# Gated linear attention and a top-1 expert feed-forward over two sequences

A Trainium2 kernel in raw Bass, and a series of changes to it. Each change is traced through the code, then its result is given.

The kernel processes two sequences in 512-token steps, with a prologue, a hardware loop of paired `tick` calls and two closing ticks; each tick runs attention and experts for one batch and, except in the last, projects tokens of the other. `pe` does the transposes and matmuls, with most float32 operands split into a high and a low float32r part; `act`, `dve` and `pool` do biases, table functions, splits, masks and normalisation, and `sp` issues nearly all the DMAs. Each engine replays the same `schedule` through `Counts`, which gives every marked instruction a number on its engine's semaphore and turns each name in `after` into a wait for that number, skipping names without a mark and counts already waited for. Transposes and all matmul results but those of `scores` and `attend` rotate over three `ring` banks. Weights are staged in buffers that later hold activations, and `loop` opens with a drain on each compute engine and waits on all four engine counts.

## The inputs

The reference program's inputs, by name, type and shape:

~~~text
L0_attn_x: float32 [2, 2048, 256]
L0_attn_Wq: float32 [256, 256]
L0_attn_bq: float32 [256]
L0_attn_Wk: float32 [256, 256]
L0_attn_bk: float32 [256]
L0_attn_Wv: float32 [256, 256]
L0_attn_bv: float32 [256]
L0_attn_Wu: float32 [256, 256]
L0_attn_bu: float32 [256]
L0_attn_Wo: float32 [256, 256]
L0_attn_bo: float32 [256]
L0_attn_scale: float32 [256]
L0_ffn_Wg: float32 [8, 256]
L0_ffn_ln_scale: float32 [8, 256]
L0_ffn_ln_bias: float32 [8, 256]
L0_ffn_W1: float32 [8, 256, 64]
L0_ffn_b1: float32 [8, 64]
L0_ffn_W2: float32 [8, 64, 256]
L0_ffn_b2: float32 [8, 256]
~~~

## The kernel

This version passes the check below.

~~~python
import concourse.bass as bass
from concourse import mybir
from contextlib import ExitStack
F32 = mybir.dt.float32
F32R = mybir.dt.float32r
BF16 = mybir.dt.bfloat16
ALU = mybir.AluOpType
ACT = mybir.ActivationFunctionType
AX = mybir.AxisListType
B, T, D = 2, 2048, 256
HEADS, DH = 8, 32
NE, HE = 8, 64
NE_LO = 32
P = 128
CH = 4
NT = CH * P
STEPS = B * T // NT
KT = D // P
HPG = P // DH
MT = NE * HE // P
LN_EPS = 1e-5
RMS_EPS = 1e-8
OFF = -1e30
ENGINES = ("pe", "act", "dve", "pool")
class Counts:
    def __init__(self, me, eng, sems, body=None):
        self.me, self.eng, self.sems, self.body = me, eng, sems, body
        self.count = {n: 0 for n in sems}
        self.start = {n: 0 for n in sems}
        self.marks = {}
        self.i = None
        self.waited = {}
        self.scaled = {}
    def value(self, sem, count):
        if self.i is None:
            return count
        return self.scaled[sem] + (self.start[sem] + count)
    def wait(self, *names, apart=False):
        issued = False
        for name in names:
            if name not in self.marks:
                continue
            sem, count = self.marks[name]
            if self.me and count > self.waited.get(sem, -10 ** 9):
                self.waited[sem] = count
                if self.i is not None or count > 0:
                    self.eng.wait_ge(self.sems[sem], self.value(sem, count))
                    issued = True
                    if self.me == "sp" and self.i is not None:
                        self.eng.sem_inc(self.apart["sp"], 1)
        if apart and issued and self.me != "sp" and self.i is not None:
            self.eng.sem_inc(self.apart[self.me], 1)
    def op(self, who, issue, after=(), mark=None, apart=False):
        ins = None
        if who == self.me:
            self.wait(*after, apart=apart)
            ins = issue(self.eng)
        if mark:
            if ins is not None:
                ins.then_inc(self.sems[who], 1)
            self.count[who] += 1
            self.marks[mark] = (who, self.count[who])
    def dma(self, who, sem, issue, after=(), n=1):
        if who == self.me:
            self.wait(*after, apart=True)
            for ins in issue(self.eng):
                ins.then_inc(self.sems[sem], 16)
        self.count[sem] += 16 * n
        self.marks[sem] = (sem, self.count[sem])
    def loop(self, times, body):
        per = {n: self.body["count"][n] if self.body else 0 for n in self.sems}
        if self.me in ENGINES:
            self.eng.drain().then_inc(self.sems[self.me], per[self.me])
        for n in self.sems:
            if n not in ENGINES and per[n] and self.me == "sp":
                self.eng.sem_inc(self.sems[n], per[n])
            self.count[n] += per[n]
            if n in ENGINES and self.me:
                self.eng.wait_ge(self.sems[n], self.count[n])
        self.start, before = dict(self.count), dict(self.count)
        self.count = {n: 0 for n in self.sems}
        if self.body:
            self.marks = {name: (sem, count - per[sem]) for name, (sem, count) in self.body["marks"].items()}
        if self.me:
            with self.eng.Fori(0, times) as i:
                self.i, self.waited = i, {}
                self.scaled = {n: self.eng.snap(i * per[n]) if per[n] else 0 for n in self.uses}
                body()
        else:
            body()
            self.found = {"count": dict(self.count), "marks": dict(self.marks)}
            per = self.count
        self.i, self.waited = None, {}
        last = {n: before[n] + (times - 1) * per[n] for n in self.sems}
        self.marks = {name: (sem, count + last[sem]) for name, (sem, count) in self.marks.items()}
        self.count = {n: before[n] + times * per[n] for n in self.sems}
def build(nc, ins, out):
    ctx = ExitStack()
    with ctx:
        def sb(name, shape, dt=F32):
            return ctx.enter_context(nc.sbuf_tensor(name, shape, dt))
        def bank(name):
            return ctx.enter_context(nc.psum_tensor(name, [P, 512], F32))
        ident = sb("ident", [P, P])
        causal = sb("causal", [P, HPG, P])
        diag = sb("diag", [P, KT, P])
        ones = sb("ones", [P, P])
        half_pow = sb("half_pow", [P, CH])
        inv_half_pow = sb("inv_half_pow", [P, CH])
        rank = sb("rank", [P, CH, NE])
        expert_off = sb("expert_off", [P, NE, HE], BF16)
        w_hi = sb("w_hi", [P, KT, 4, D], F32R)
        w_lo = sb("w_lo", [P, KT, 4, D], F32R)
        wo_hi = sb("wo_hi", [P, KT, D], F32R)
        wo_lo = sb("wo_lo", [P, KT, D], F32R)
        w1_hi = sb("w1_hi", [P, KT, NE * HE], F32R)
        w1_lo = sb("w1_lo", [P, KT, NE * HE], F32R)
        w2_hi = sb("w2_hi", [P, MT, D], F32R)
        w2_lo = sb("w2_lo", [P, MT, D], F32R)
        wg = sb("wg", [P, KT, P], F32R)
        b2 = sb("b2", [P, D], F32R)
        cols = sb("cols", [P, 16 + 3 * KT * NE])
        vecs = cols[:, 0:16]
        ln_cols = cols[:, 16:16 + 2 * KT * NE].rearrange("p (w k e) -> p w k e", w=2, k=KT)
        wg_cols = cols[:, 16 + 2 * KT * NE:].rearrange("p (k e) -> p k e", k=KT)
        h_bias = sb("h_bias", [P, MT])
        x_in = [sb(f"x_in{b}", [P, CH, D]) for b in (0, 1)]
        xn = sb("xn", [P, CH, D])
        xn_hi = sb("xn_hi", [P, KT, NT], F32R)
        xn_lo = sb("xn_lo", [P, KT, NT], F32R)
        xh_hi = sb("xh_hi", [P, KT, NT], F32R)
        xh_lo = sb("xh_lo", [P, KT, NT], F32R)
        pre = [sb(f"pre{j}", [P, NT]) for j in (0, 1)]
        act_out = [sb(f"act_out{j}", [P, NT]) for j in (0, 1)]
        kT = [sb(f"kT{b}", [P, KT, NT]) for b in (0, 1)]
        qT = [sb(f"qT{b}", [P, KT, NT]) for b in (0, 1)]
        uT = [sb(f"uT{b}", [P, KT, NT]) for b in (0, 1)]
        vT = sb("vT", [P, KT, NT])
        q_heads = sb("q_heads", [P, KT, HPG, NT])
        k_tok = sb("k_tok", [P, CH, D])
        v_tok = sb("v_tok", [P, CH, D])
        energy = [sb(f"energy{c}", [P, KT, 512]) for c in (0, 1)]
        state = [sb(f"state{b}", [P, D]) for b in (0, 1)]
        kv_new = sb("kv_new", [P, D])
        g = sb("g", [P, KT, NT])
        g_hi = sb("g_hi", [P, KT, NT], F32R)
        g_lo = sb("g_lo", [P, KT, NT], F32R)
        h = [sb(f"h{j}", [P, NT]) for j in (0, 1)]
        h_hi = sb("h_hi", [P, MT, NT], F32R)
        h_lo = sb("h_lo", [P, MT, NT], F32R)
        ya = sb("ya", [P, KT, NT])
        yf = sb("yf", [P, KT, NT])
        sq = ya
        x_res = sb("x_res", [P, CH, D])
        o = sb("o", [P, CH, D])
        off_T = [sb(f"off_T{b}", [P, NT], BF16) for b in (0, 1)]
        on_T = [sb(f"on_T{b}", [P, NT], F32R) for b in (0, 1)]
        logit_T = sb("logit_T", [P, NT])
        onehot = sb("onehot", [P, CH, P])
        logit = sb("logit", [P, CH, NE])
        hit = sb("hit", [P, CH, NE])
        top = sb("top", [P, CH])
        win = sb("win", [P, CH])
        ssq = sb("ssq", [P, NT])
        stats = [sb(f"stats{j}", [P, CH, 6]) for j in (0, 1)]
        mv = [sb(f"mv{j}", [P, CH, 2]) for j in (0, 1)]
        eps_var = [sb(f"eps_var{j}", [P, CH]) for j in (0, 1)]
        neg_mean = [sb(f"neg_mean{j}", [P, CH]) for j in (0, 1)]
        rstd = [sb(f"rstd{j}", [P, CH]) for j in (0, 1)]
        shift = [sb(f"shift{j}", [P, CH]) for j in (0, 1)]
        ms = sb("ms", [P, CH])
        rms = sb("rms", [P, CH])
        rinv = sb("rinv", [P, CH])
        w_raw = {"k": energy[0][:, 0, :], "v": energy[0][:, 1, :], "q": energy[1][:, 0, :], "u": energy[1][:, 1, :]}
        w1_raw, w2_raw = x_res[:, :, :].rearrange("p c d -> p (c d)"), g[:, :, :].rearrange("p k n -> p (k n)")
        wo_raw, b2_raw = o[:, 0:KT, :].rearrange("p c d -> p (c d)"), kv_new
        w1_sc, wo_sc = yf[:, :, :], h[0]
        ring = [bank(f"ring{r}") for r in range(3)]
        e_bank = [bank(f"energy_bank{t}") for t in range(KT)]
        o_bank = [bank(f"att_bank{t}") for t in range(KT)]
        kv_bank = bank("kv_bank")
        dma_sems = ["w_k", "w_v", "w_q", "w_u", "w_o", "w_1", "w_2", "w_small", "x_even", "x_odd", "heads",
                    "res", "store"]
        sems = {n: ctx.enter_context(nc.semaphore(f"s_{n}")) for n in list(ENGINES) + dma_sems}
        apart = {n: ctx.enter_context(nc.semaphore(f"s_apart_{n}")) for n in ("dve", "pool", "sp")}
        x_steps = ins["x"].rearrange("b (i c p) d -> i b p c d", c=CH, p=P)
        out_steps = out.rearrange("b (i c p) d -> i b p c d", c=CH, p=P)
        def f32(ap):
            return ap.bitcast(F32)
        def schedule(c):
            op, dma = c.op, c.dma
            turn = [0]
            def next_bank():
                r = turn[0] % len(ring)
                turn[0] += 1
                return ring[r], f"ring{r} free"
            def split(dst_hi, dst_lo, src, after, free, name, who="dve"):
                op("act", lambda e: e.activation(dst_hi, src, ACT.Copy), after=after, mark=f"{name} hi")
                op(who, lambda e: e.tensor_tensor(dst_lo, src, f32(dst_hi), ALU.subtract),
                   after=(f"{name} hi",), mark=f"{name} split")
                if free:
                    c.marks[free] = c.marks[f"{name} split"]
            def load_x(i, b):
                dma("sp", ("x_even", "x_odd")[b], lambda e: [e.dma_start(x_in[b][:, :, :], x_steps[i, b])],
                    after=(f"xh{b} transposed",))
            def norm(b, j, src, dst, src_ready, dst_free, who, meanwhile=lambda: None):
                def stat(e):
                    for k in range(CH):
                        last = e.bn_stats(stats[j][:, k, :], src[:, k, :])
                    return last
                op("dve", stat, after=src_ready, mark=f"stats{j}")
                def aggr(e):
                    for k in range(CH):
                        last = e.bn_aggr(mv[j][:, k, :], stats[j][:, k, :])
                    return last
                op("dve", aggr, after=(f"stats{j}", f"norm{j} scalars"), mark=f"mv{j}", apart=True)
                op("pool", lambda e: e.tensor_scalar(eps_var[j][:, :], mv[j][:, :, 1], LN_EPS, 1.0, ALU.add, ALU.mult),
                   after=(f"mv{j}",), mark=f"eps_var{j}", apart=True)
                op("pool", lambda e: e.tensor_scalar(neg_mean[j][:, :], mv[j][:, :, 0], -1.0, 1.0, ALU.mult, ALU.mult),
                   mark=f"neg_mean{j}")
                op("pool", lambda e: e.tensor_tensor(rstd[j][:, :], eps_var[j][:, :], inv_half_pow[:, :], ALU.pow),
                   after=(f"eps_var{j}",), mark=f"rstd{j}")
                op("pool", lambda e: e.tensor_tensor(shift[j][:, :], neg_mean[j][:, :], rstd[j][:, :], ALU.mult),
                   after=(f"rstd{j}", f"neg_mean{j}"), mark=f"norm{j} scalars")
                meanwhile()
                def apply(e):
                    for k in range(CH):
                        last = e.tensor_scalar(dst[:, k, :], src[:, k, :], rstd[j][:, k:k + 1], shift[j][:, k:k + 1],
                                               ALU.mult, ALU.add)
                    return last
                op(who, apply, after=(f"norm{j} scalars",) + dst_free, mark=f"norm{j} done", apart=(who == "pool"))
            def norm_x(b, who="pool", **meanwhile):
                norm(b, 0, x_in[b], xn, (("x_even", "x_odd")[b],), ("xn transposed",), who, **meanwhile)
            def norm_again(b, who="pool"):
                norm(b, 1, xn, x_in[b], ("norm0 done",), (), who)
                c.marks[f"xh{b} ready"] = c.marks["norm1 done"]
            def transpose_tokens(src, t, name, ready, done=None):
                bk, free = next_bank()
                def go(e):
                    for k in range(CH):
                        last = e.transpose(bk[:, k * P:(k + 1) * P], src[:, k, t * P:(t + 1) * P], ident[:, :])
                    return last
                op("pe", go, after=(ready, free), mark=name)
                return bk, free
            def transpose_xn(t):
                bk, free = transpose_tokens(xn, t, f"xn T{t}", "norm0 done")
                c.marks["xn transposed"] = c.marks[f"xn T{t}"]
                split(xn_hi[:, t, :], xn_lo[:, t, :], bk[:, :], (f"xn T{t}", "projected"), free, f"xnT{t}")
            def transpose_xh(b, t):
                bk, free = transpose_tokens(x_in[b], t, f"xh T{t}", f"xh{b} ready")
                c.marks[f"xh{b} transposed"] = c.marks[f"xh T{t}"]
                split(xh_hi[:, t, :], xh_lo[:, t, :], bk[:, :], (f"xh T{t}", "hidden products"), free, f"xhT{t}")
            def products(bk, passes, first=True, last=True):
                def go(e):
                    for n, (w, x) in enumerate(passes):
                        ins_ = e.matmul(bk, w, x, start=(n == 0), stop=(n == len(passes) - 1))
                    return ins_
                return go
            def three(w_h, w_l, x_h, x_l, tiles):
                out_ = []
                for k in range(tiles):
                    out_ += [(w_h(k), x_h(k)), (w_h(k), x_l(k)), (w_l(k), x_h(k))]
                return out_
            def project(b, what, t, weight=()):
                wi = "kvqu".index(what)
                j = t
                bk, free = next_bank()
                name = f"{what}{t}"
                rows = slice(t * P, (t + 1) * P)
                op("pe", products(bk[:, :], three(lambda k: w_hi[:, k, wi, rows], lambda k: w_lo[:, k, wi, rows],
                                                  lambda k: xn_hi[:, k, :], lambda k: xn_lo[:, k, :], KT)),
                   after=("xnT0 split", "xnT1 split", free) + weight, mark=f"{name} product")
                c.marks["projected"] = c.marks[f"{name} product"]
                op("act", lambda e: e.activation(pre[j][:, :], bk[:, :], ACT.Identity,
                                                 bias=vecs[:, 2 * wi + t:2 * wi + t + 1]),
                   after=(f"{name} product", f"pre{j} used") + weight, mark=f"{name} pre")
                c.marks[free] = c.marks[f"{name} pre"]
                dst = {"k": kT[b], "v": vT, "q": qT[b], "u": uT[b]}[what]
                if what in "kq":
                    op("act", lambda e: e.activation(act_out[j][:, :], pre[j][:, :], ACT.Exp),
                       after=(f"{name} pre",), mark=f"{name} exp")
                    op("dve", lambda e: e.tensor_scalar(pre[j][:, :], pre[j][:, :], -1.0, -1.0, ALU.add, ALU.max),
                       after=(f"{name} exp",), mark=f"{name} linear")
                    op("dve", lambda e: e.scalar_tensor_tensor(dst[:, t, :], act_out[j][:, :], 1.0, pre[j][:, :],
                                                               ALU.min, ALU.add),
                       after=(f"{name} linear",) + ((f"heads",) if what == "q" else ()), mark=f"{name} ready{b}")
                else:
                    op("act", lambda e: e.activation(act_out[j][:, :], pre[j][:, :], ACT.Tanh, scale=0.5),
                       after=(f"{name} pre",), mark=f"{name} tanh")
                    op("dve", lambda e: e.scalar_tensor_tensor(dst[:, t, :], act_out[j][:, :], 1.0, pre[j][:, :],
                                                               ALU.add, ALU.mult),
                       after=(f"{name} tanh",) + (("v in tokens",) if what == "v" else ()), mark=f"{name} ready{b}")
                c.marks[f"pre{j} used"] = c.marks[f"{name} ready{b}"]
            def spread_heads(b, after=()):
                def go(e):
                    return [e.dma_start(q_heads[DH * n:DH * (n + 1), :, n, :], qT[b][DH * n:DH * (n + 1), :, :])
                            for n in range(HPG)]
                dma("sp", "heads", go, after=(f"q0 ready{b}", f"q1 ready{b}", "scores") + after, n=HPG)
            def gate_logits(weight=()):
                bk, free = next_bank()
                op("pe", products(bk[:, :], [(wg[:, k, :], x[:, k, :]) for k in range(KT) for x in (xn_hi, xn_lo)]),
                   after=("xnT0 split", "xnT1 split", free) + weight, mark="logits")
                c.marks["projected"] = c.marks["logits"]
                op("act", lambda e: e.activation(logit_T[:, :], bk[:, :], ACT.Copy),
                   after=("logits", "logits in tokens"), mark="logit_T")
                c.marks[free] = c.marks["logit_T"]
            def choose_expert():
                bk, free = next_bank()
                parts = bk[:, :].rearrange("p (c n) -> p c n", c=CH)
                lt = logit[:, :, :]
                def go(e):
                    for k in range(CH):
                        last = e.transpose(bk[:, k * P:(k + 1) * P], logit_T[:, k * P:(k + 1) * P], ident[:, :])
                    return last
                op("pe", go, after=("logit_T", free), mark="logits in tokens")
                wide = [P, CH, NE]
                op("dve", lambda e: e.tensor_copy(lt, parts[:, :, NE_LO:NE_LO + NE]), after=("logits in tokens",),
                   mark="logit lo")
                op("dve", lambda e: e.tensor_tensor(lt, parts[:, :, 0:NE], lt, ALU.add), after=("logit lo",),
                   mark="logit")
                c.marks[free] = c.marks["logit"]
                op("dve", lambda e: e.tensor_reduce(top[:, :], lt, AX.X, ALU.max), after=("logit",), mark="top")
                op("dve", lambda e: e.tensor_tensor(hit[:, :, :], lt, top[:, :].unsqueeze(2).to_broadcast(wide),
                                                    ALU.is_equal), after=("top",), mark="hit")
                op("dve", lambda e: e.tensor_tensor(hit[:, :, :], hit[:, :, :], rank[:, :, :], ALU.mult),
                   after=("hit",), mark="ranked")
                op("dve", lambda e: e.tensor_reduce(win[:, :], hit[:, :, :], AX.X, ALU.max), after=("ranked",),
                   mark="win")
                for col in (0, NE_LO):
                    op("dve", lambda e, col=col: e.tensor_tensor(
                        onehot[:, :, col:col + NE], hit[:, :, :], win[:, :].unsqueeze(2).to_broadcast(wide),
                        ALU.is_equal), after=("win", "onehot transposed"), mark="onehot")
            def gate_rows(b):
                bk, free = next_bank()
                def go(e):
                    for k in range(CH):
                        last = e.transpose(bk[:, k * P:(k + 1) * P], onehot[:, k, :], ident[:, :])
                    return last
                op("pe", go, after=("onehot", free), mark="onehot transposed")
                op("dve", lambda e: e.tensor_scalar(off_T[b][0:NE, :], bk[0:NE, :], -1.0, 1.0, ALU.mult, ALU.add),
                   after=("onehot transposed", "hidden products"), mark="off_T")
                op("dve", lambda e: e.tensor_copy(on_T[b][:, :], bk[:, :]),
                   after=(f"expert products{b}",), mark="on_T")
                c.marks[free] = c.marks["on_T"]
            def to_tokens(src, dst, what, half, ready, dst_free):
                bk, free = next_bank()
                def go(e):
                    for k in (0, 1):
                        for t in range(KT):
                            col = k * D + t * P
                            tok = (2 * half + k) * P
                            last = e.transpose(bk[:, col:col + P], src[:, t, tok:tok + P], ident[:, :])
                    return last
                name = f"{what} T{half}"
                op("pe", go, after=ready + (free,), mark=name)
                c.marks[f"{what} in tokens"] = c.marks[name]
                op("act", lambda e: e.activation(dst[:, 2 * half:2 * half + 2, :].rearrange("p c d -> p (c d)"),
                                                 bk[:, :], ACT.Copy), after=(name,) + dst_free,
                   mark=f"{what}_tok{half}")
                c.marks[free] = c.marks[f"{what}_tok{half}"]
            def scores(b, k):
                for t in range(KT):
                    op("pe", lambda e, t=t: e.matmul(
                        e_bank[t][:, :].rearrange("p (h n) -> p h n", h=HPG),
                        kT[b][:, t, k * P:(k + 1) * P], q_heads[:, t, :, k * P:(k + 1) * P], start=True, stop=True),
                       after=("heads", f"k{t} ready{b}", f"energy{t} masked"), mark=f"scores{t}")
                    op("dve", lambda e, t=t: e.tensor_tensor(
                        energy[k % 2][:, t, :], e_bank[t][:, :], causal[:, :, :].rearrange("p h n -> p (h n)"),
                        ALU.mult), after=(f"scores{t}", f"attended{k % 2}"), mark=f"energy{t} masked")
                c.marks["scores"] = c.marks["scores1"]
            def attend(b, k):
                for t in range(KT):
                    def go(e, t=t):
                        tok = slice(k * P, (k + 1) * P)
                        e.matmul(o_bank[t][:, tok], state[b][:, t * P:(t + 1) * P], qT[b][:, t, tok],
                                 start=True, stop=False, skip_group_check=True)
                        for n in range(HPG):
                            last = e.matmul(o_bank[t][DH * n:DH * (n + 1), tok],
                                            v_tok[:, k, t * P + DH * n:t * P + DH * (n + 1)],
                                            energy[k % 2][:, t, P * n:P * (n + 1)],
                                            start=False, stop=True, skip_group_check=True,
                                            tile_position=(0, DH * n))
                        return last
                    op("pe", go, after=(f"energy{t} masked", f"state{b}", "v_tok0", "v_tok1", f"att{t} read"),
                       mark=f"att{t}")
                c.marks[f"attended{k % 2}"] = c.marks["att1"]
                def kv(e):
                    for t in range(KT):
                        cols = slice(t * P, (t + 1) * P)
                        last = e.matmul(kv_bank[:, cols], k_tok[:, k, cols], v_tok[:, k, cols],
                                        start=True, stop=True)
                    return last
                op("pe", kv, after=("k_tok0", "k_tok1", "kv masked"), mark="kv")
                op("dve", lambda e: e.tensor_tensor(kv_new[:, :], kv_bank[:, 0:D],
                                                    diag[:, :, :].rearrange("p t n -> p (t n)"), ALU.mult),
                   after=("kv", f"state{b}"), mark="kv masked")
                op("dve", lambda e: e.tensor_tensor(state[b][:, :], state[b][:, :], kv_new[:, :], ALU.add),
                   after=("kv masked", "att1"), mark=f"state{b}")
            def attention_out(b):
                for t in range(KT):
                    op("act", lambda e, t=t: e.activation(sq[:, t, :], o_bank[t][:, :], ACT.Square),
                       after=(f"att{t}", "ya in tokens"), mark=f"sq{t}")
                    op("dve", lambda e, t=t: e.tensor_tensor(g[:, t, :], o_bank[t][:, :], uT[b][:, t, :], ALU.mult),
                       after=(f"sq{t}", f"u{t} ready{b}", f"g{t} split"), mark=f"g{t}")
                    c.marks[f"att{t} read"] = c.marks[f"g{t}"]
                    if t == KT - 1:
                        op("pool", lambda e: e.tensor_tensor(sq[:, 0, :], sq[:, 0, :], sq[:, 1, :], ALU.add),
                           after=("sq0", "sq1"), mark="sq sum")
                    op("dve", lambda e, t=t: e.tensor_copy(g_hi[:, t, :], g[:, t, :]),
                       after=(f"g{t}", "wo products"), mark=f"g{t} hi")
                    op("pool", lambda e, t=t: e.tensor_tensor(g_lo[:, t, :], g[:, t, :], f32(g_hi[:, t, :]),
                                                              ALU.subtract),
                       after=(f"g{t} hi",), mark=f"g{t} split")
            def sum_squares():
                bk, free = next_bank()
                op("pe", products(bk[:, :], [(ones[:, :], sq[:, 0, :])]),
                   after=("sq sum", free), mark="ssq product")
                op("act", lambda e: e.activation(ssq[:, :], bk[:, :], ACT.Copy),
                   after=("ssq product", "ssq in tokens"), mark="ssq")
                c.marks[free] = c.marks["ssq"]
            def inverse_rms():
                bk, free = next_bank()
                def go(e):
                    for k in range(CH):
                        last = e.transpose(bk[:, k * P:(k + 1) * P], ssq[:, k * P:(k + 1) * P], ident[:, :])
                    return last
                op("pe", go, after=("ssq", free), mark="ssq in tokens")
                op("dve", lambda e: e.tensor_scalar(ms[:, :], bk[:, :].rearrange("p (c n) -> p c n", c=CH)[:, :, 0], 1.0 / D, None, ALU.mult),
                   after=("ssq in tokens",), mark="ms")
                c.marks[free] = c.marks["ms"]
                op("pool", lambda e: e.tensor_tensor(rms[:, :], ms[:, :], half_pow[:, :], ALU.pow),
                   after=("ms",), mark="rms")
                op("pool", lambda e: e.tensor_scalar(rms[:, :], rms[:, :], RMS_EPS, 1.0, ALU.add, ALU.mult),
                   after=("rms",), mark="rms eps", apart=True)
                op("dve", lambda e: e.reciprocal(rinv[:, :], rms[:, :]), after=("rms eps",), mark="rinv")
            def attention_product(t):
                bk, free = next_bank()
                cols = slice(t * P, (t + 1) * P)
                op("pe", products(bk[:, :], three(lambda k: wo_hi[:, k, cols], lambda k: wo_lo[:, k, cols],
                                                  lambda k: g_hi[:, k, :], lambda k: g_lo[:, k, :], KT)),
                   after=("g0 split", "g1 split", free), mark="wo products")
                op("act", lambda e: e.activation(ya[:, t, :], bk[:, :], ACT.Copy),
                   after=("wo products", "ssq product", "ya in tokens"), mark=f"ya{t}")
                c.marks[free] = c.marks[f"ya{t}"]
            def hidden(b, m):
                bk, free = next_bank()
                cols = slice(m * P, (m + 1) * P)
                j = m % 2
                op("pe", products(bk[:, :], three(lambda k: w1_hi[:, k, cols], lambda k: w1_lo[:, k, cols],
                                                  lambda k: xh_hi[:, k, :], lambda k: xh_lo[:, k, :], KT)
                                  + [(expert_off[:, 2 * m:2 * m + 2, :].rearrange("p e j -> p (e j)"),
                                      off_T[b][:, :])]),
                   after=("xhT0 split", "xhT1 split", "off_T", free), mark="hidden products")
                op("act", lambda e: e.activation(h[j][:, :], bk[:, :], ACT.Gelu, bias=h_bias[:, m:m + 1]),
                   after=("hidden products", f"h{j} split"), mark=f"h{j}")
                c.marks[free] = c.marks[f"h{j}"]
                op("dve", lambda e: e.tensor_copy(h_hi[:, m, :], h[j][:, :]),
                   after=(f"h{j}", "expert products"), mark=f"h{j} hi")
                op("pool", lambda e: e.tensor_tensor(h_lo[:, m, :], h[j][:, :], f32(h_hi[:, m, :]), ALU.subtract),
                   after=(f"h{j} hi",), mark=f"h{j} split")
            def expert_product(b, t):
                bk, free = next_bank()
                cols = slice(t * P, (t + 1) * P)
                op("pe", products(bk[:, :], [(b2[:, cols], on_T[b][:, :])]
                                  + three(lambda k: w2_hi[:, k, cols], lambda k: w2_lo[:, k, cols],
                                          lambda k: h_hi[:, k, :], lambda k: h_lo[:, k, :], MT)),
                   after=("on_T", "h0 split", "h1 split", free), mark="expert products")
                c.marks[f"expert products{b}"] = c.marks["expert products"]
                op("act", lambda e: e.activation(yf[:, t, :], bk[:, :], ACT.Identity, bias=vecs[:, 8 + t:9 + t]),
                   after=("expert products", "yf in tokens"), mark=f"yf{t}")
                c.marks[free] = c.marks[f"yf{t}"]
            def load_residual(i, b):
                dma("sp", "res", lambda e: [e.dma_start(x_res[:, :, :], x_steps[i, b])], after=("attention added",))
            def finish(i, b):
                for half in (0, 1):
                    bk, free = next_bank()
                    def tr(src):
                        def go(e):
                            for k in (0, 1):
                                for t in range(KT):
                                    tok = (2 * half + k) * P
                                    last = e.transpose(bk_[:, k * D + t * P:k * D + (t + 1) * P],
                                                       src[:, t, tok:tok + P], ident[:, :])
                            return last
                        return go
                    bk_ = bk
                    op("pe", tr(ya), after=("ya0", "ya1", free), mark="ya in tokens")
                    def add(e):
                        for k in (0, 1):
                            n = 2 * half + k
                            last = e.scalar_tensor_tensor(o[:, n, :], bk[:, k * D:(k + 1) * D], rinv[:, n:n + 1],
                                                          x_res[:, n, :], ALU.mult, ALU.add)
                        return last
                    op("dve", add, after=("ya in tokens", "rinv", "res", "store"), mark="attention added")
                    c.marks[free] = c.marks["attention added"]
                for half in (0, 1):
                    bk, free = next_bank()
                    bk_ = bk
                    op("pe", tr_at(yf, bk, half), after=("yf0", "yf1", free), mark="yf in tokens")
                    both = slice(2 * half, 2 * half + 2)
                    op("dve", lambda e: e.tensor_tensor(o[:, both, :].rearrange("p c d -> p (c d)"),
                                                        o[:, both, :].rearrange("p c d -> p (c d)"), bk[:, :],
                                                        ALU.add),
                       after=("yf in tokens", "attention added"), mark="o")
                    c.marks[free] = c.marks["o"]
                dma("sp", "store", lambda e: [e.dma_start(out_steps[i, b], o[:, :, :])], after=("o",))
            def tr_at(src, bk, half):
                def go(e):
                    for k in (0, 1):
                        for t in range(KT):
                            tok = (2 * half + k) * P
                            last = e.transpose(bk[:, k * D + t * P:k * D + (t + 1) * P],
                                               src[:, t, tok:tok + P], ident[:, :])
                    return last
                return go
            def constants():
                op("pool", lambda e: e.memset(ident[:, :], 0.0), mark="ident 0")
                op("pool", lambda e: e.affine_select(out=ident[:, :], in_=ident[:, :], compare_op=ALU.not_equal,
                                                     fill=1.0, base=0, pattern=[[-1, P]], channel_multiplier=1),
                   after=("ident 0",), mark="ident")
                op("pool", lambda e: e.memset(causal[:, :, :], 0.5), mark="causal 0")
                op("pool", lambda e: e.affine_select(out=causal[:, :, :], in_=causal[:, :, :], compare_op=ALU.is_ge,
                                                     fill=0.0, base=0, pattern=[[0, HPG], [1, P]],
                                                     channel_multiplier=-1),
                   after=("causal 0",), mark="causal")
                op("pool", lambda e: e.memset(expert_off[:, :, :], OFF), mark="expert_off 0")
                op("pool", lambda e: e.affine_select(out=expert_off[:, :, :], in_=expert_off[:, :, :],
                                                     compare_op=ALU.is_equal, fill=0.0, base=0,
                                                     pattern=[[-1, NE], [0, HE]], channel_multiplier=1),
                   after=("expert_off 0",), mark="expert_off")
                op("pool", lambda e: e.memset(half_pow[:, :], 0.5))
                op("pool", lambda e: e.memset(inv_half_pow[:, :], -0.5), mark="powers")
                def zeros(e):
                    e.memset(diag[:, :, :], 0.0)
                    e.memset(ones[:, :], 1.0)
                    for n in range(NE):
                        e.memset(rank[:, :, n:n + 1], float(NE - n))
                    for b in (0, 1):
                        e.memset(state[b][:, :], 0.0)
                        e.memset(off_T[b][:, :], 0.0)
                        e.memset(f32(on_T[b][:, :]), 0.0)
                    e.memset(f32(wg[:, :, :]), 0.0)
                    e.memset(onehot[:, :, :], 0.0)
                    return e.memset(f32(b2[:, :]), 0.0)
                op("dve", zeros, mark="zeros")
                for b in (0, 1):
                    c.marks[f"state{b}"] = c.marks["zeros"]
                def blocks(e):
                    for n in range(HPG):
                        last = e.memset(diag[DH * n:DH * (n + 1), :, DH * n:DH * (n + 1)], 0.5)
                    return last
                op("dve", blocks, after=("zeros",), mark="diag")
            def load_weights():
                dma("act", "w_small", lambda e: [e.dma_start(cols[:, :], ins["cols"])]
                    + [e.dma_start(b2_raw[row:row + NE, :], ins["b2"]) for row in (0, NE_LO)], n=3)
                load_x(0, 0)
                for wi, what in enumerate("kvqu"):
                    dma("sp", f"w_{what}", lambda e, what=what, wi=wi: [e.dma_start(w_raw[what], ins["w_in"][wi])])
                load_x(0, 1)
                dma("sp", "w_1", lambda e: [e.dma_start(w1_raw, ins["w_1"])])
                dma("sp", "w_2", lambda e: [e.dma_start(w2_raw, ins["w_2"])])
                dma("sp", "w_o", lambda e: [e.dma_start(wo_raw, ins["w_o"])])
            def small_weights():
                op("dve", lambda e: e.tensor_copy(wg[:, :, 0:NE], wg_cols), after=("zeros", "w_small"), mark="wg hi")
                for row in (0, NE_LO):
                    op("dve", lambda e, row=row: e.tensor_copy(b2[row:row + NE, :], b2_raw[row:row + NE, :]),
                       mark="b2 hi")
                op("dve", lambda e: e.tensor_tensor(wg[:, :, NE_LO:NE_LO + NE], wg_cols, f32(wg[:, :, 0:NE]),
                                                    ALU.subtract), after=("wg hi",), mark="wg")
                lo = slice(NE_LO, NE_LO + NE)
                op("dve", lambda e: e.tensor_tensor(b2[lo, :], b2_raw[lo, :], f32(b2[lo, :]), ALU.subtract),
                   after=("b2 hi",), mark="b2")
            def input_weight(what, who="dve"):
                wi = "kvqu".index(what)
                raw = w_raw[what].rearrange("p (k e) -> p k e", k=KT)
                split(w_hi[:, :, wi, :], w_lo[:, :, wi, :], raw, (f"w_{what}",), None, f"W{what}", who)
            def expert_weights():
                raw1 = w1_raw.rearrange("p (k n) -> p k n", k=KT)
                for k in range(KT):
                    op("pool", lambda e, k=k: e.tensor_tensor(
                        w1_sc[:, k, :].rearrange("p (x j) -> p x j", x=NE),
                        raw1[:, k, :].rearrange("p (x j) -> p x j", x=NE),
                        ln_cols[:, 0, k, :].unsqueeze(2).to_broadcast([P, NE, HE]), ALU.mult),
                       after=("w_small", "w_1"), mark=f"W1{k} scaled")
                    split(w1_hi[:, k, :], w1_lo[:, k, :], w1_sc[:, k, :], (f"W1{k} scaled",), None, f"W1{k}", "pool")
                raw2 = w2_raw.rearrange("p (m d) -> p m d", m=MT)
                split(w2_hi[:, :, :], w2_lo[:, :, :], raw2, ("w_2",), None, "W2", "pool")
                bk, free = next_bank()
                def go(e):
                    for m in range(MT):
                        for k in range(KT):
                            last = e.matmul(bk[:, 2 * m:2 * m + 2], raw1[:, k, m * P:(m + 1) * P],
                                            ln_cols[:, 1, k, 2 * m:2 * m + 2], start=(k == 0), stop=(k == KT - 1))
                    return last
                op("pe", go, after=("w_small", "w_1", free), mark="ln_bias product")
                pairs = bk[:, 0:2 * MT].rearrange("p (m x) -> p m x", x=2)
                for x in (0, 1):
                    rows = slice(HE * x, HE * (x + 1))
                    op("dve", lambda e, x=x, rows=rows: e.tensor_tensor(
                        h_bias[rows, :], pairs[rows, :, x], vecs[rows, 12:16], ALU.add),
                       after=("ln_bias product",), mark="h_bias")
                c.marks[free] = c.marks["h_bias"]
            def output_weight():
                for k in range(KT):
                    op("dve", lambda e, k=k: e.tensor_scalar(wo_sc[:, k * D:(k + 1) * D], wo_raw[:, k * D:(k + 1) * D],
                                                             vecs[:, 10 + k:11 + k], 0.5, ALU.mult, ALU.mult),
                       after=("w_o", "w_small"), mark="Wo scaled")
                split(wo_hi[:, :, :], wo_lo[:, :, :], wo_sc[:, :].rearrange("p (k e) -> p k e", k=KT),
                      ("Wo scaled",), None, "Wo")
            def tick(i, b, project_next=True, norm_next=True):
                n = 1 - b
                turn[0] = 0
                ni = i + b
                units = [(w, t) for w in "kvqu" for t in range(KT)]
                load_residual(i, b)
                if norm_next:
                    load_x(i + 1, b)
                for k in range(CH):
                    scores(b, k)
                    if project_next:
                        for w, t in units[2 * k:2 * k + 2]:
                            project(n, w, t)
                    attend(b, k)
                    if k == 0 and norm_next:
                        norm_x(b)
                    if k == 2 and norm_next:
                        norm_again(b)
                if project_next:
                    gate_logits()
                    spread_heads(n)
                attention_out(b)
                hidden(b, 0)
                hidden(b, 1)
                if norm_next:
                    transpose_xn(0)
                    transpose_xn(1)
                sum_squares()
                hidden(b, 2)
                hidden(b, 3)
                if project_next:
                    choose_expert()
                attention_product(0)
                attention_product(1)
                inverse_rms()
                if project_next:
                    for half in (0, 1):
                        to_tokens(kT[n], k_tok, "k", half, (f"k0 ready{n}", f"k1 ready{n}"), ("kv",))
                    for half in (0, 1):
                        to_tokens(vT, v_tok, "v", half, (f"v0 ready{n}", f"v1 ready{n}"), ("kv",))
                    transpose_xh(n, 0)
                    transpose_xh(n, 1)
                expert_product(b, 0)
                expert_product(b, 1)
                if project_next:
                    gate_rows(n)
                finish(i, b)
            c.op("act", lambda e: e.preload_act_table(ACT.Exp))
            constants()
            load_weights()
            norm_x(0, "dve", meanwhile=lambda: input_weight("k"))
            transpose_xn(0)
            transpose_xn(1)
            for what in "vqu":
                input_weight(what, "pool")
            norm_again(0, "dve")
            small_weights()
            op("pool", lambda e: e.memset(q_heads[:, :, :, :], 0.0), mark="q_heads 0")
            for w in "kvqu":
                for t in range(KT):
                    project(0, w, t, (f"W{w} split", "w_small"))
                if w == "k":
                    norm_x(1)
            gate_logits(("wg",))
            spread_heads(0, ("q_heads 0",))
            norm_again(1)
            transpose_xh(0, 0)
            transpose_xh(0, 1)
            choose_expert()
            expert_weights()
            output_weight()
            transpose_xn(0)
            transpose_xn(1)
            for half in (0, 1):
                to_tokens(kT[0], k_tok, "k", half, ("k0 ready0", "k1 ready0"), ())
            for half in (0, 1):
                to_tokens(vT, v_tok, "v", half, ("v0 ready0", "v1 ready0"), ())
            gate_rows(0)
            pairs = STEPS // 2
            def body():
                tick(c.i if c.i is not None else 0, 0)
                tick(c.i if c.i is not None else 0, 1)
            c.loop(pairs - 1, body)
            tick(pairs - 1, 0, norm_next=False)
            tick(pairs - 1, 1, project_next=False, norm_next=False)
            if c.me == "sp":
                c.wait("store")
        dry = Counts(None, None, sems)
        schedule(dry)
        body = dry.found
        walks = {}
        for me in list(ENGINES) + ["sp"]:
            walks[me] = body
        uses = list(sems)
        block = ctx.enter_context(nc.Block())
        def run(me, eng):
            c = Counts(me, eng, sems, body)
            c.uses = uses
            c.apart = apart
            schedule(c)
        @block.tensor
        def _(eng):
            run("pe", eng)
        @block.scalar
        def _(eng):
            run("act", eng)
        @block.vector
        def _(eng):
            run("dve", eng)
        @block.gpsimd
        def _(eng):
            run("pool", eng)
        @block.sync
        def _(eng):
            run("sp", eng)
def kernel(**inputs):
    import numpy as np
    import concourse.bacc as bacc
    from concourse.bass_utils import run_bass_kernel_spmd
    nc = bacc.Bacc("TRN2", target_bir_lowering=False, num_devices=1)
    a = {name.replace("L0_attn_", "").replace("L0_ffn_", ""): np.asarray(v) for name, v in inputs.items()}
    def by_feature(w):
        return w.T.reshape(KT, P, -1).transpose(1, 0, 2)
    vecs = np.concatenate([a[n].reshape(-1) for n in ("bk", "bv", "bq", "bu", "bo", "scale", "b1")]).reshape(16, P)
    laid = {
        "x": a["x"],
        "w_in": np.stack([by_feature(a[f"W{n}"]).reshape(P, -1) for n in "kvqu"]),
        "w_o": by_feature(a["Wo"]).reshape(P, -1),
        "w_1": by_feature(a["W1"].transpose(0, 2, 1).reshape(NE * HE, D)).reshape(P, -1),
        "w_2": a["W2"].reshape(MT, P, D).transpose(1, 0, 2).reshape(P, -1),
        "b2": a["b2"],
        "cols": np.concatenate([vecs.T] + [by_feature(a[n]).reshape(P, -1) for n in ("ln_scale", "ln_bias", "Wg")],
                               axis=1),
    }
    arrays, ins = {}, {}
    for name, value in laid.items():
        arrays[f"in_{name}"] = np.ascontiguousarray(value)
        ins[name] = nc.dram_tensor(f"in_{name}", value.shape, mybir.dt.from_np(value.dtype),
                                   kind="ExternalInput").ap()
    out = nc.dram_tensor("out", (B, T, D), F32, kind="ExternalOutput").ap()
    build(nc, ins, out)
    result = run_bass_kernel_spmd(nc, [arrays], core_ids=[0])
    return result.results[0]["out"]
~~~

## The check

Each version is built for the chip and then run in the instruction-level simulator with its race detector on. The run must end, and the outputs must be finite and agree with the reference within bounds. A version can fail by a data race (a PSUM bank conflict among them), a semaphore race, a deadlock, NaN or inf, wrong values, a read of memory that it has not written, or a refusal by the build. The simulator fills memory that was never written with NaN and refuses most reads of bytes that still belong to an earlier tile.

## Change 1, to the kernel above

~~~diff
--- before.py
+++ after.py
@@ -273,7 +273,7 @@
                 c.marks["projected"] = c.marks[f"{name} product"]
                 op("act", lambda e: e.activation(pre[j][:, :], bk[:, :], ACT.Identity,
                                                  bias=vecs[:, 2 * wi + t:2 * wi + t + 1]),
-                   after=(f"{name} product", f"pre{j} used") + weight, mark=f"{name} pre")
+                   after=(f"{name} product", f"pre{j} used"), mark=f"{name} pre")
                 c.marks[free] = c.marks[f"{name} pre"]
                 dst = {"k": kT[b], "v": vT, "q": qT[b], "u": uT[b]}[what]
                 if what in "kq":
~~~

The change drops `weight` from the waits of the `act` instruction in `project` that writes `pre[j]`, leaving it on the `pe` product. Two things are to be checked: whether the `vecs` bias read there is ordered after the `w_small` DMA through the product's mark, and whether later `act` reads of `vecs`, as in `expert_product`, are ordered after that DMA.

In the prologue `project(0, w, t, (f"W{w} split", "w_small"))` passes both names to the `pe` product, whose `after` still ends in `+ weight`. `load_weights` puts three DMAs on `w_small`, each adding 16, so `pe` waits for 48, the full total, before the `k0` matmuls. The `act` instruction keeps f"{name} product", an increment attached to the last of those matmuls. The bias `vecs[:, 0:1]` of `k0` is therefore read after `cols` has landed. The other dropped name, f"W{w} split", guards `w_hi` and `w_lo`, and this `act` instruction reads only `bk` and `vecs`.

`expert_product` reads `vecs[:, 8 + t:9 + t]` on `act` after "expert products", without naming `w_small`. `act` takes its stream in order and has already stood at the wait for the `k0` product in the prologue, and that product stood behind the 48. Every later `act` read of `vecs`, in the loop and in the closing ticks, issues behind that wait. Both places hold.

Verdict: it passes the check.

Result: the version passed the check.

## Change 2, on top of change 1

~~~diff
--- before.py
+++ after.py
@@ -203,7 +203,7 @@
             def load_x(i, b):
                 dma("sp", ("x_even", "x_odd")[b], lambda e: [e.dma_start(x_in[b][:, :, :], x_steps[i, b])],
                     after=(f"xh{b} transposed",))
-            def norm(b, j, src, dst, src_ready, dst_free, who, meanwhile=lambda: None):
+            def norm(b, j, src, dst, src_ready, dst_free, who):
                 def stat(e):
                     for k in range(CH):
                         last = e.bn_stats(stats[j][:, k, :], src[:, k, :])
@@ -222,7 +222,6 @@
                    after=(f"eps_var{j}",), mark=f"rstd{j}")
                 op("pool", lambda e: e.tensor_tensor(shift[j][:, :], neg_mean[j][:, :], rstd[j][:, :], ALU.mult),
                    after=(f"rstd{j}", f"neg_mean{j}"), mark=f"norm{j} scalars")
-                meanwhile()
                 def apply(e):
                     for k in range(CH):
                         last = e.tensor_scalar(dst[:, k, :], src[:, k, :], rstd[j][:, k:k + 1], shift[j][:, k:k + 1],
@@ -570,10 +569,10 @@
                 lo = slice(NE_LO, NE_LO + NE)
                 op("dve", lambda e: e.tensor_tensor(b2[lo, :], b2_raw[lo, :], f32(b2[lo, :]), ALU.subtract),
                    after=("b2 hi",), mark="b2")
-            def input_weight(what, who="dve"):
+            def input_weight(what):
                 wi = "kvqu".index(what)
                 raw = w_raw[what].rearrange("p (k e) -> p k e", k=KT)
-                split(w_hi[:, :, wi, :], w_lo[:, :, wi, :], raw, (f"w_{what}",), None, f"W{what}", who)
+                split(w_hi[:, :, wi, :], w_lo[:, :, wi, :], raw, (f"w_{what}",), None, f"W{what}")
             def expert_weights():
                 raw1 = w1_raw.rearrange("p (k n) -> p k n", k=KT)
                 for k in range(KT):
@@ -657,17 +656,19 @@
             c.op("act", lambda e: e.preload_act_table(ACT.Exp))
             constants()
             load_weights()
-            norm_x(0, "dve", meanwhile=lambda: input_weight("k"))
-            transpose_xn(0)
-            transpose_xn(1)
-            for what in "vqu":
-                input_weight(what, "pool")
+            norm_x(0, "dve")
             norm_again(0, "dve")
             small_weights()
             op("pool", lambda e: e.memset(q_heads[:, :, :, :], 0.0), mark="q_heads 0")
+            for what in "kv":
+                input_weight(what)
+            transpose_xn(0)
+            transpose_xn(1)
+            for what in "qu":
+                input_weight(what)
             for w in "kvqu":
                 for t in range(KT):
-                    project(0, w, t, (f"W{w} split", "w_small"))
+                    project(0, w, t, (f"W{w} split",))
                 if w == "k":
                     norm_x(1)
             gate_logits(("wg",))
~~~

The change removes `meanwhile` from `norm`, puts every `input_weight` split on `dve` after `small_weights`, moves the first `transpose_xn` calls after `norm_again`, and drops `w_small` from the waits of `project`. Two things are to be checked: whether each `vecs` read in `project` is ordered after the `w_small` DMA, and whether `xn` keeps batch 0's values until `transpose_xn` and `norm_again` have read it.

The first `dve` instruction of `small_weights`, `e.tensor_copy(wg[:, :, 0:NE], wg_cols)`, waits on "w_small" at 48, which is three DMAs of 16. All four `input_weight` calls now follow it, and `split` defaults to `who="dve"`, so each f"W{what} split" is a `dve` increment issued behind that wait. In the prologue's `project` calls, `pe` waits for the split's count or a higher `dve` count, and `act` waits for f"{name} product" before reading `vecs`. The chain runs from `w_small` through `dve` and `pe` to `act`, so every bias read in `project` is ordered.

`norm_x(0, "dve")` writes `xn` and marks "norm0 done". Its readers are the two `transpose_xn` calls, `pe` counts 1 and 2, and `norm_again(0, "dve")`, which writes `x_in[0]` and not `xn`. The next writer is `norm_x(1)` on `pool`. Its `apply` waits on "xn transposed", which is `pe` count 2. Before that, `pool` waits on "mv0", a `dve` mark queued behind the `apply` of `norm_again`. Both readers finish before `xn` is overwritten.

Verdict: it passes the check.

Result: the version passed the check.

## Change 3, on top of change 1

~~~diff
--- before.py
+++ after.py
@@ -667,7 +667,7 @@
             op("pool", lambda e: e.memset(q_heads[:, :, :, :], 0.0), mark="q_heads 0")
             for w in "kvqu":
                 for t in range(KT):
-                    project(0, w, t, (f"W{w} split", "w_small"))
+                    project(0, w, t, (f"W{w} split",))
                 if w == "k":
                     norm_x(1)
             gate_logits(("wg",))
~~~

The change drops `w_small` from the `weight` tuple of the prologue's `project` calls, leaving only the matching `W{w} split` mark. Two things are to be checked: whether the `dve` wait on `w_small` in `small_weights` precedes the marks that release the `k` products and their `vecs` reads, and whether the `pool` splits of `v`, `q` and `u` leave their `vecs` reads ordered after that DMA.

`dve` runs the prologue in this order: the `k` split, called as `meanwhile` inside `norm_x(0, "dve", ...)`, the two `xnT` splits, `norm_again`, then `small_weights`, whose `wg` copy waits for `w_small` at 48. The `k0` product waits on "xnT0 split", "xnT1 split" and "Wk split", three `dve` marks that all come before that copy. Its bank `ring2` has no free mark yet. It is `pe` count 3, and `act` needs only that count, since "pre0 used" is also unmarked.

`act` then reads `vecs[:, 0:1]` in `cols`. `act` issued that DMA itself, but the Trainium skill's page "DMA: Bandwidth & Descriptors" says that only the full semaphore count shows that data has landed, and nothing on this chain has waited on `w_small`. The read of `cols` races with its load.

The `pool` splits of `v`, `q` and `u` do not wait on `w_small` either. There `v0` waits on "pre0 used", the mark of "k0 ready0", a `dve` instruction behind `small_weights`, so from `v0` on `act` is ordered. The `k` reads break.

Verdict: it fails with a data race.

Result: the version failed with a data race.

~~~text
RaceCondition: Single-core race (core 0)
READ(cols) without proper synchronization with prior op WRITE(cols) that updates s_w_small to 16, but this READ only waited on s_w_small >= 0. The prior op is SDMA packets on HWDGE queue of Activation (qActDynamicHW) engines 0,1,2,3,4,5,6,7,8,9,10,11,12,13,14,15 (#0 on engine 0).
Prior Instruction I-1421 : ACT DMACopy out=[dt.float32@cols_set:[[64, 128], [1, 64]]] in=[dt.float32@in_cols_set:[[64, 128], [1, 64]]] queue=qActDynamicHW mode=Copy oob_is_err=True cce_op=AluOpType.bypass single_packet=False ant_dge_precooked=True  update:S[s_w_small]+=16
[cut]
~~~

## Change 4, to the kernel above

~~~diff
--- before.py
+++ after.py
@@ -665,9 +665,15 @@
             norm_again(0, "dve")
             small_weights()
             op("pool", lambda e: e.memset(q_heads[:, :, :, :], 0.0), mark="q_heads 0")
+            for what in "kv":
+                input_weight(what)
+            transpose_xn(0)
+            transpose_xn(1)
+            for what in "qu":
+                input_weight(what)
             for w in "kvqu":
                 for t in range(KT):
-                    project(0, w, t, (f"W{w} split", "w_small"))
+                    project(0, w, t, (f"W{w} split",))
                 if w == "k":
                     norm_x(1)
             gate_logits(("wg",))
~~~

The change adds a second set of `input_weight` and `transpose_xn` calls after `small_weights`, keeping the first, and drops `w_small` from the waits of `project`. Two things are to be checked: whether each `vecs` read in `project` is ordered after the `w_small` DMA, and whether the second `act` writes of `w_hi` and `xn_hi` are ordered after the first splits' reads of them.

The second `input_weight` calls overwrite the marks "Wk split" to "Wu split" with `dve` counts issued after `small_weights`, whose `wg` copy waits for `w_small` at 48. In `project` both the `pe` product and the `act` instruction wait on those marks. The `vecs` reads are ordered.

On `act` the writes run `k`, `xnT0`, `xnT1`, `v`, `q`, `u`, then `k`, `v` again. The second `k` write is covered: `act` waited on "xn T0", which waited on "norm0 done", behind the first "Wk split" on `dve`. The second `v` write names only "w_v", and 16 is not above the 16 already waited for, so no wait is issued. Nothing since the first `v` write has brought back a mark that follows it, so `act` rewrites `w_hi[:, :, 1, :]` unordered with its own first write and with the `pool` read in "Wv split".

The second "xnT0 hi" is likewise unordered with the first "xnT0 split", but comes later on `act`. Both `v` writes carry equal values, so a chip would keep the same bytes; the race rule is what breaks.

Verdict: it fails with a data race.

Result: the version failed with a data race.

~~~text
RaceCondition: Single-core race (core 0)
WRITE(w_hi) without proper synchronization with prior op WRITE(w_hi) which is Activation instruction #7, but this WRITE is only synchronized with Activation instructions through #4.
Prior Instruction I-1438 : ACT Activation wait:S[s_w_v]>=16 out=[dt.float32r@w_hi_set+256:[[2048, 128], [1024, 2], [1, 256]]] in=[dt.float32@energy0_set+512:[[1024, 128], [1, 512]], 0, 1, 0] func=ActivationFunctionType.Copy  update:S[s_act]++1
Current Instruction I-1444 : ACT Activation out=[dt.float32r@w_hi_set+256:[[2048, 128], [1024, 2], [1, 256]]] in=[dt.float32@energy0_set+512:[[1024, 128], [1, 512]], 0, 1, 0] func=ActivationFunctionType.Copy  update:S[s_act]++1
~~~

## Change 5, to the kernel above

~~~diff
--- before.py
+++ after.py
@@ -172,13 +172,15 @@
         rms = sb("rms", [P, CH])
         rinv = sb("rinv", [P, CH])
         w_raw = {"k": energy[0][:, 0, :], "v": energy[0][:, 1, :], "q": energy[1][:, 0, :], "u": energy[1][:, 1, :]}
-        w1_raw, w2_raw = x_res[:, :, :].rearrange("p c d -> p (c d)"), g[:, :, :].rearrange("p k n -> p (k n)")
-        wo_raw, b2_raw = o[:, 0:KT, :].rearrange("p c d -> p (c d)"), kv_new
-        w1_sc, wo_sc = yf[:, :, :], h[0]
+        w1_raw, w2_raw = ya[:, :, :].rearrange("p k n -> p (k n)"), g[:, :, :].rearrange("p k n -> p (k n)")
+        w1_sc = energy[0][:, :, :]
+        wo_raw, wo_sc = o[:, 0:2, :].rearrange("p c d -> p (c d)"), o[:, 2:4, :].rearrange("p c d -> p (c d)")
+        b2_raw = k_tok[:, 0, :]
         ring = [bank(f"ring{r}") for r in range(3)]
         e_bank = [bank(f"energy_bank{t}") for t in range(KT)]
         o_bank = [bank(f"att_bank{t}") for t in range(KT)]
         kv_bank = bank("kv_bank")
+        kv_sum = [kv_bank[:, b * D:(b + 1) * D] for b in (0, 1)]
         dma_sems = ["w_k", "w_v", "w_q", "w_u", "w_o", "w_1", "w_2", "w_small", "x_even", "x_odd", "heads",
                     "res", "store"]
         sems = {n: ctx.enter_context(nc.semaphore(f"s_{n}")) for n in list(ENGINES) + dma_sems}
@@ -194,8 +196,11 @@
                 r = turn[0] % len(ring)
                 turn[0] += 1
                 return ring[r], f"ring{r} free"
-            def split(dst_hi, dst_lo, src, after, free, name, who="dve"):
-                op("act", lambda e: e.activation(dst_hi, src, ACT.Copy), after=after, mark=f"{name} hi")
+            def split(dst_hi, dst_lo, src, after, free, name, rounds="act", who="dve"):
+                if rounds == "act":
+                    op("act", lambda e: e.activation(dst_hi, src, ACT.Copy), after=after, mark=f"{name} hi")
+                else:
+                    op("dve", lambda e: e.tensor_copy(dst_hi, src), after=after, mark=f"{name} hi")
                 op(who, lambda e: e.tensor_tensor(dst_lo, src, f32(dst_hi), ALU.subtract),
                    after=(f"{name} hi",), mark=f"{name} split")
                 if free:
@@ -231,8 +236,8 @@
                 op(who, apply, after=(f"norm{j} scalars",) + dst_free, mark=f"norm{j} done", apart=(who == "pool"))
             def norm_x(b, who="pool", **meanwhile):
                 norm(b, 0, x_in[b], xn, (("x_even", "x_odd")[b],), ("xn transposed",), who, **meanwhile)
-            def norm_again(b, who="pool"):
-                norm(b, 1, xn, x_in[b], ("norm0 done",), (), who)
+            def norm_again(b, who="pool", **meanwhile):
+                norm(b, 1, xn, x_in[b], ("norm0 done",), (), who, **meanwhile)
                 c.marks[f"xh{b} ready"] = c.marks["norm1 done"]
             def transpose_tokens(src, t, name, ready, done=None):
                 bk, free = next_bank()
~~~

The change moves weight staging to other buffers, adds an unused `kv_sum`, gives `norm_again` a `meanwhile` pass-through, and inserts a `rounds` parameter before `who` in `split`. Two things are to be checked: whether `split` calls passing an engine name positionally still produce correctly ordered high and low parts, and whether `pool` writes `w1_sc` in `energy[0]` only after `w_raw`'s `k` and `v` are read.

`input_weight` ends its `split` call with `who` in seventh position, and `expert_weights` puts "pool" there. That position is now `rounds`, so "dve" and "pool" both take the `else` branch: `dve` runs `tensor_copy(dst_hi, src)` behind the same `after` names, and `who` stays "dve". The subtraction waits on f"{name} hi", a `dve` count, before reading `dst_hi`, and f"{name} split" follows both. The parts are ordered.

`w_raw["k"]` and `w_raw["v"]` fill `energy[0]`, and `dve` reads them in the `k` and `v` splits. `norm_again(0, "dve")` comes after all four splits, and its "mv1" is waited on by `pool` for `eps_var1`. The Trainium skill's page "PSUM — Partial Sum Buffer" calls the VectorE queue strict FIFO, so that count covers the splits, and `pool` writes `w1_sc` later in its stream.

`b2_raw` in `k_tok` is read in `small_weights`, and `act` writes `k_tok` only after `pe` waited on "k0 ready0", a later `dve` mark. `ya` and `o` are next reused inside `loop`, behind its drains and waits.

Verdict: it passes the check.

Result: the version passed the check.

## Change 6, on top of change 2

~~~diff
--- before.py
+++ after.py
@@ -228,8 +228,8 @@
                                                ALU.mult, ALU.add)
                     return last
                 op(who, apply, after=(f"norm{j} scalars",) + dst_free, mark=f"norm{j} done", apart=(who == "pool"))
-            def norm_x(b, who="pool", **meanwhile):
-                norm(b, 0, x_in[b], xn, (("x_even", "x_odd")[b],), ("xn transposed",), who, **meanwhile)
+            def norm_x(b, who="pool"):
+                norm(b, 0, x_in[b], xn, (("x_even", "x_odd")[b],), ("xn transposed",), who)
             def norm_again(b, who="pool"):
                 norm(b, 1, xn, x_in[b], ("norm0 done",), (), who)
                 c.marks[f"xh{b} ready"] = c.marks["norm1 done"]
@@ -660,15 +660,9 @@
             norm_again(0, "dve")
             small_weights()
             op("pool", lambda e: e.memset(q_heads[:, :, :, :], 0.0), mark="q_heads 0")
-            for what in "kv":
-                input_weight(what)
-            transpose_xn(0)
-            transpose_xn(1)
-            for what in "qu":
-                input_weight(what)
             for w in "kvqu":
                 for t in range(KT):
-                    project(0, w, t, (f"W{w} split",))
+                    project(0, w, t, (f"W{w} split", "w_small"))
                 if w == "k":
                     norm_x(1)
             gate_logits(("wg",))
~~~

The change removes `**meanwhile` from `norm_x`, deletes the prologue's `input_weight` calls and the `transpose_xn` calls between them, and restores `w_small` to the waits of `project`. Two things are to be checked: whether `xn_hi` and `xn_lo` hold batch 0's transposed tokens when `project` and `gate_logits` first read them, and whether `w_hi` and `w_lo` are written before the first `project` product.

`xn_hi` and `xn_lo` are written by the `split` in `transpose_xn`. After the diff the first `transpose_xn` calls stand behind `output_weight`, after `norm_x(1)` has put batch 1 into `xn`. The prologue's `project` and `gate_logits` calls come earlier, and their "xnT0 split" and "xnT1 split" have no mark, so `wait` takes `continue`. Batch 0's transposed tokens are absent when first read.

`w_hi` and `w_lo` are written by the `split` in `input_weight`, and the prologue now goes from `small_weights` and the `q_heads` memset straight to `project`. "Wk split" has no mark, and neither has "ring0 free", so the only wait issued for the `k0` product is `w_small` at 48. `pe` then runs its first pair, `w_hi[:, 0, 0, 0:128]` with `xn_hi[:, 0, :]`, and neither has been written.

`w_hi` is the stationary operand. The Trainium skill's page "TensorE: Matmul & The Clock Gate" puts loading it before the moving operand streams, so the unwritten `w_hi` is met before the unwritten `xn_hi`.

Verdict: it reads memory that it has not written, or goes out of bounds.

Result: the version read memory that it had not written, or went out of bounds.

~~~text
RuntimeError: Attempt to read data for sbuf tensor w_hi (id: 14) accessed memory that's uninitialized
~~~
